# Paired operand loads with pre-ordered bf16 parts, max rows issued from the sync queue, and a smoother placement of the expert tiles

A Trainium2 kernel in raw Bass, reviewed for correctness before it was run.

## The reference

~~~python
import numpy as np
import jax
import jax.numpy as jnp
def _softmax(x, axis=-1):
    return jax.nn.softmax(x, axis=axis)
def _gelu(x):
    return jax.nn.gelu(x, approximate=True)
def _silu(x):
    return jax.nn.silu(x)
def _sigmoid(x):
    return jax.nn.sigmoid(x)
def _layernorm(x, axis=-1, eps=1e-05):
    m = jnp.mean(x, axis=axis, keepdims=True)
    v = jnp.var(x, axis=axis, keepdims=True)
    return (x - m) / jnp.sqrt(v + eps)
def _scatter_add(tgt, idx, src, axis=0):
    return tgt.at[idx].add(src)
def _segment_sum(src, seg, n):
    return jax.ops.segment_sum(src, seg, n)
kernel_name = 'mk_prb_d1_jaxref_r8_7f3f34'
def setup_inputs(seed: int=0):
    np.random.seed(seed)
    _w = jnp.asarray
    def _L0_attn_setup():
        import jax, jax.numpy as jnp
        import numpy as np
        D_MODEL = 128
        N_HEADS = 16
        N_GROUPS = 4
        D_K = D_MODEL // N_HEADS
        HEADS_PER_GROUP = N_HEADS // N_GROUPS
        def rope(x):
            s, d = (x.shape[1], x.shape[2])
            theta = 1.0 / 10000.0 ** (jnp.arange(d // 2, dtype=jnp.float32) / (d // 2))
            ang = jnp.arange(s, dtype=jnp.float32)[:, None] * theta[None, :]
            cos, sin = (jnp.cos(ang), jnp.sin(ang))
            xe, xo = (x[..., 0::2], x[..., 1::2])
            return jnp.concatenate([xe * cos - xo * sin, xe * sin + xo * cos], axis=-1)
        key = jax.random.key(seed)
        k1, k2, k3, k4, k5 = jax.random.split(key, 5)
        b, s = (1, 256)
        scale = 0.02
        X = jax.random.normal(k1, (b, s, D_MODEL), dtype=jnp.float32)
        W_q = jax.random.normal(k2, (D_MODEL, D_MODEL), dtype=jnp.float32) * scale
        W_k = jax.random.normal(k3, (N_GROUPS * D_K, D_MODEL), dtype=jnp.float32) * scale
        W_v = jax.random.normal(k4, (N_GROUPS * D_K, D_MODEL), dtype=jnp.float32) * scale
        W_o = jax.random.normal(k5, (D_MODEL, D_MODEL), dtype=jnp.float32) * scale
        return {'X': X, 'W_q': W_q, 'W_k': W_k, 'W_v': W_v, 'W_o': W_o}
    _L0_attn_in = _L0_attn_setup()
    def _L0_ffn_setup():
        import jax, jax.numpy as jnp
        import numpy as np
        B, S, D, F, E = (1, 128, 128, 512, 8)
        EPS = 1e-05
        def _sublayer(xs, g, b, W1e, b1e, W2e, b2e):
            mu = jnp.mean(xs, axis=-1, keepdims=True)
            var = jnp.mean(jnp.square(xs - mu), axis=-1, keepdims=True)
            h = (xs - mu) * jax.lax.rsqrt(var + EPS) * g + b
            return xs + jax.nn.relu(h @ W1e.T + b1e) @ W2e.T + b2e
        key = jax.random.key(seed)
        ks = jax.random.split(key, 4)
        x = jax.random.normal(ks[0], (B, S, D), jnp.float32)
        centroids = jax.random.normal(ks[1], (E, D), jnp.float32) * 0.1
        gamma = jnp.ones((E, D), jnp.float32)
        beta = jnp.zeros((E, D), jnp.float32)
        W1 = jax.random.normal(ks[2], (E, F, D), jnp.float32) * 0.02
        b1 = jnp.zeros((E, F), jnp.float32)
        W2 = jax.random.normal(ks[3], (E, D, F), jnp.float32) * 0.02
        b2 = jnp.zeros((E, D), jnp.float32)
        return {'x': x, 'centroids': centroids, 'gamma': gamma, 'beta': beta, 'W1': W1, 'b1': b1, 'W2': W2, 'b2': b2}
    _L0_ffn_in = _L0_ffn_setup()
    _d = {'L0_attn_X': _L0_attn_in['X'], 'L0_attn_W_q': _L0_attn_in['W_q'], 'L0_attn_W_k': _L0_attn_in['W_k'], 'L0_attn_W_v': _L0_attn_in['W_v'], 'L0_attn_W_o': _L0_attn_in['W_o'], 'L0_ffn_centroids': _L0_ffn_in['centroids'], 'L0_ffn_gamma': _L0_ffn_in['gamma'], 'L0_ffn_beta': _L0_ffn_in['beta'], 'L0_ffn_W1': _L0_ffn_in['W1'], 'L0_ffn_b1': _L0_ffn_in['b1'], 'L0_ffn_W2': _L0_ffn_in['W2'], 'L0_ffn_b2': _L0_ffn_in['b2']}
    _x0 = _d['L0_attn_X']
    _d['L0_attn_X'] = jax.random.normal(jax.random.fold_in(jax.random.key(seed), 1), (8, 512, 128), dtype=_x0.dtype)
    del _x0
    return _d
def reference(L0_attn_X, L0_attn_W_q, L0_attn_W_k, L0_attn_W_v, L0_attn_W_o, L0_ffn_centroids, L0_ffn_gamma, L0_ffn_beta, L0_ffn_W1, L0_ffn_b1, L0_ffn_W2, L0_ffn_b2):
    def _L0_attn_ref(X, W_q, W_k, W_v, W_o):
        import jax, jax.numpy as jnp
        import numpy as np
        D_MODEL = 128
        N_HEADS = 16
        N_GROUPS = 4
        D_K = D_MODEL // N_HEADS
        HEADS_PER_GROUP = N_HEADS // N_GROUPS
        def rope(x):
            s, d = (x.shape[1], x.shape[2])
            theta = 1.0 / 10000.0 ** (jnp.arange(d // 2, dtype=jnp.float32) / (d // 2))
            ang = jnp.arange(s, dtype=jnp.float32)[:, None] * theta[None, :]
            cos, sin = (jnp.cos(ang), jnp.sin(ang))
            xe, xo = (x[..., 0::2], x[..., 1::2])
            return jnp.concatenate([xe * cos - xo * sin, xe * sin + xo * cos], axis=-1)
        b, s, _ = X.shape
        Xr = rope(X)
        Q = (Xr @ W_q.T).reshape(b, s, N_HEADS, D_K).transpose(0, 2, 1, 3)
        K = (Xr @ W_k.T).reshape(b, s, N_GROUPS, D_K).transpose(0, 2, 1, 3)
        V = (Xr @ W_v.T).reshape(b, s, N_GROUPS, D_K).transpose(0, 2, 1, 3)
        Q = Q.reshape(b, N_GROUPS, HEADS_PER_GROUP, s, D_K)
        scores = jnp.einsum('bghsd,bgtd->bghst', Q, K) / jnp.sqrt(jnp.float32(D_K))
        mask = jnp.triu(jnp.ones((s, s), dtype=scores.dtype), k=1) * -1000000000.0
        attn = jax.nn.softmax(scores + mask, axis=-1)
        out = jnp.einsum('bghst,bgtd->bghsd', attn, V)
        out = out.reshape(b, N_HEADS, s, D_K).transpose(0, 2, 1, 3).reshape(b, s, D_MODEL)
        return out @ W_o.T
    def _L0_ffn_ref(x, centroids, gamma, beta, W1, b1, W2, b2):
        import jax, jax.numpy as jnp
        import numpy as np
        B, S, D, F, E = (1, 128, 128, 512, 8)
        EPS = 1e-05
        def _sublayer(xs, g, b, W1e, b1e, W2e, b2e):
            mu = jnp.mean(xs, axis=-1, keepdims=True)
            var = jnp.mean(jnp.square(xs - mu), axis=-1, keepdims=True)
            h = (xs - mu) * jax.lax.rsqrt(var + EPS) * g + b
            return xs + jax.nn.relu(h @ W1e.T + b1e) @ W2e.T + b2e
        feats = x.reshape(-1, x.shape[-1])
        scores = jax.lax.stop_gradient(feats @ centroids.T)
        expert = jnp.argmax(scores, axis=1)
        onehot = jax.nn.one_hot(expert, E, dtype=feats.dtype)
        alpha = jax.nn.sigmoid(jnp.sum(feats * centroids[expert], axis=-1, keepdims=True))
        ys = jax.vmap(_sublayer, in_axes=(None, 0, 0, 0, 0, 0, 0))(feats, gamma, beta, W1, b1, W2, b2)
        y = jnp.einsum('te,etd->td', onehot, ys)
        out = alpha * y + (1.0 - alpha) * feats
        return out.reshape(x.shape)
    x = L0_attn_X
    xn = _layernorm(x, axis=-1)
    x = x + _L0_attn_ref(xn, L0_attn_W_q, L0_attn_W_k, L0_attn_W_v, L0_attn_W_o) + _L0_ffn_ref(xn, L0_ffn_centroids, L0_ffn_gamma, L0_ffn_beta, L0_ffn_W1, L0_ffn_b1, L0_ffn_W2, L0_ffn_b2)
    return x
_drawn_inputs = setup_inputs
def setup_inputs(seed=0):
    import zlib
    import numpy as np
    out = dict(_drawn_inputs(seed))
    spreads = {'L0_ffn_gamma': (1.0, 0.6),
     'L0_ffn_beta': (0.0, 2.0),
     'L0_ffn_b1': (0.0, 0.618),
     'L0_ffn_b2': (0.0, 0.1)}
    factors = {'L0_attn_W_q': 8.0, 'L0_attn_W_k': 8.0, 'L0_attn_W_v': 8.0, 'L0_attn_W_o': 8.0}
    for name, (base, spread) in spreads.items():
        noise = np.random.default_rng([zlib.crc32(name.encode()), seed]).standard_normal(out[name].shape)
        drawn = base * np.exp(spread * noise) if base else spread * noise
        out[name] = jnp.asarray(drawn.astype(out[name].dtype))
    for name, factor in factors.items():
        out[name] = (out[name] * factor).astype(out[name].dtype)
    return out
~~~

## The kernel before

This version passed the check below.

Parts that the change does not touch are left out, as marked.

~~~python
from contextlib import ExitStack
import numpy as np
import concourse.bass as bass
from concourse import mybir
F32 = mybir.dt.float32
BF16 = mybir.dt.bfloat16
I32 = mybir.dt.int32
ALU = mybir.AluOpType
ACT = mybir.ActivationFunctionType
AX = mybir.AxisListType.X
P = 128
NB = 8
NI = 4
NK = NB * NI
S = 512
D = 128
NH = 16
NG = 4
NS = NB * NG
E = 8
F = 512
EPS = 1e-5
SCALE = 1.0 / float(np.sqrt(np.float32(8)))
NT = (NK * P + E * (P - 1)) // P
ROW = 1168
C_W1, C_W2, C_G, C_B, C_B1, C_B2 = 0, 512, 1024, 1025, 1026, 1040
K_ID, K_COS, K_SIN, K_EARLY = 0, 128, 384, 640
K_TRI, K_ONE, K_IE, K_IE8, K_J, K_T, K_P, K_Z, K_TOK, K_MASK = 640, 768, 896, 904, 912, 944, 984, 985, 1017, 1049
K_SEG = K_MASK + 512
KW = K_SEG + E * NK
XW = D + 4
C_TOK, C_RS = D, D + 1
NY = NK * P + NT * P
QRUNS = [(0, 3), (24, 2), (40, 1)]
KRUNS = [(0, 0, 3), (24, 1, 2), (40, 2, 1)]
QPART = [0, 1, 2, 0, 1, 0]
KPART = [0, 0, 0, 1, 1, 2]
ROWS = 48
ROWSM = 50
MXU = [(0, [(0, 3, 0)]), (1, [(0, 3, 0)]), (0, [(1, 3, 0)]), (1, [(1, 3, 0)]),
       (0, [(0, 2, 0), (0, 0, 384)]), (1, [(0, 2, 0), (0, 0, 384)]),
       (0, [(1, 2, 0), (1, 0, 384)]), (1, [(1, 2, 0), (1, 0, 384)]),
       (0, [(0, 1, 0), (1, 1, 256)]), (1, [(0, 1, 0), (1, 1, 256)])]
MXC = [0, 1, 2, 3, 4, 6, 8, 10, 12, 14, 16]
SCU = [(1, [(0, 1, 0, 0)]), (0, [(0, 1, 0, 0)]), (1, [(1, 1, 0, 0)]), (0, [(1, 1, 0, 0)]),
       (1, [(0, 1, 1, 0), (0, 1, 3, 384)]), (0, [(0, 1, 1, 0), (0, 1, 3, 384)]),
       (1, [(1, 1, 1, 0), (1, 1, 3, 384)]), (0, [(1, 1, 1, 0), (1, 1, 3, 384)]),
       (1, [(0, 2, 2, 0)]), (0, [(0, 2, 2, 0)])]
SCO = [512, 0, 1536, 1024, 2560, 2048, 3584, 3072, 4608, 4096]
NU = 10
CUTS = [(4, 0), (8, 1), (8, 3), (10, 2)]
CUT = [0, 1, 3, 2]
LAST = 2
W = 5
SO, PO, OO, HO = 12, 17, 20, 21
VO = [0, 1, 2, 1]
ROUTE = 12
STATS = {3: 1, 4: 2, 5: 4, 6: 5, 7: 6}
NORM = {1: 3, 2: 4, 3: 7, 4: 8, 5: 10, 6: 11, 7: 12}
ROPE = {1: 4, 2: 6, 3: 8, 4: 11, 5: 13, 6: 15, 7: 18}
XNT = {0: 0, 1: 1, 2: 3, 3: 4, 4: 6, 5: 7, 6: 9, 7: 10}
TURN = {1: 8, 2: 14, 3: 19, 4: 25, 5: 31, 6: 36, 7: 42}
SCAT = 20
TILES = 51
END = W * NS - 9
SE = {NS - 1: W * NS + 7}
VE, OE = [3, 5, 5, 5], 5
LATE = W * NS + 15
LAST_S = LATE + 2
HALVED = (5, 6)
BLANK = 4
INV = {1: (0, 1), 2: (1, 3), 3: (3, 5), 4: (5, NB)}
INVERTED = {b: i for i, (b0, b1) in INV.items() for b in range(b0, b1)}
def prob(h, j):
    o = 4096 + 512 * (h % 2) + 256 * (h // 2) if j == 2 else (2048 if j else 0) + 512 * h + (384 if j == 3 else 0)
    return o, S - j * P
def add(table, s, item):
    table.setdefault(s, []).append(item)
def plan():
    t = {k: {} for k in ("stats var inv norm fill rope xnT rsc xrT K Q V ops resid route counts weights scatter load xn in up dn out mx split sc mT "
                         "pv O od rc den dload mix wo Ot aT").split()}
    for n in range(NS):
        b, g = n // NG, n % NG
        so = SE.get(n, W * n + SO)
        for j in range(NU):
            add(t["mx"], W * n + j // 2, (n, j))
            add(t["sc"], so + j // 2, (n, j))
        add(t["split"], W * n + 4, n)
        add(t["mT"], W * n + 6, n)
        last = n == NS - 1
        for j in (0, 1, 3, 2):
            add(t["pv"], so + (VE[j] if last else PO - SO + VO[j]), (n, j))
        add(t["O"], so + (OE if last else OO - SO), n)
        if b < NB - 1:
            add(t["od"], W * n + HO, n)
            if g == NG - 1:
                for kind, after in (("rc", 3), ("den", 6), ("dload", 9), ("mix", 12), ("wo", 13)):
                    add(t[kind], W * n + HO + after, b)
        else:
            add(t["Ot"], so + (OE + 1 if last else HO - SO), n)
            if g == NG - 1:
                add(t["aT"], so + OE + 2, b)
                add(t["wo"], so + OE + 3, b)
    for b in range(3, NB):
        add(t["stats"], STATS[b], b)
    for i, s in ((3, 2), (4, 6), (5, 9)):
        add(t["var"], s, i)
    for i, s in ((2, 1), (3, 5), (4, 9), (5, 12)):
        add(t["inv"], s, i)
    for b in range(1, NB):
        add(t["norm"], NORM[b], b)
        add(t["rope"], ROPE[b], b)
        for kind, after in (("xrT", 0), ("K", 1), ("Q", 2), ("V", 3)):
            add(t[kind], TURN[b] + after, b)
    add(t["V"], 1, 0)
    for b in range(NB):
        add(t["xnT"], XNT[b], b)
        add(t["rsc"], XNT[b] + 1, b)
    for n in range(NG, NS):
        for par in range(2):
            add(t["ops"], W * n - 8 + par + (3 if n == NG else 0), (n, par))
    for i in range(13):
        add(t["route"], ROUTE + 2 * i // 3, i)
    add(t["counts"], ROUTE + 3, 0)
    for i in range(5):
        add(t["weights"], ROUTE + 9 + 6 * i, i)
    for i in range(3):
        add(t["load"], TILES - 3, i)
    for k in range(NK):
        add(t["scatter"], SCAT + k * 5 // 6, k)
    for b in range(NB):
        add(t["resid"], 4 * W * b + 26, b)
    cost = {"mx": 0.11, "sc": 0.11, "K": 0.2, "Q": 0.43, "wo": 0.8}
    for s in range(TILES):
        load = sum(c * len(t[kind].get(s, [])) for kind, c in cost.items())
        load += sum((0.85, 0.64, 0.43, 0.21)[j] for n, j in t["pv"].get(s, []))
        for i in range(round(max(0, 1.25 - load) / 0.22)):
            add(t["fill"], s, i)
    tiles(t)
    return t
def misc_uses(t, first, last):
    uses = []
    def use(kind, s, after, items):
        uses.extend((kind, i, s, s + after) for i in items)
    for s in range(first, last):
        for b in t["wo"].get(s, []):
            use("wo", s, 1 if b < NB - 1 else LAST_S, [b])
        use("mT", s, 0, t["mT"].get(s, []))
        use("xT", s, 0, t["in"].get(s, []))
        use("rsc", s, 0, t["rsc"].get(s, []))
        use("xnT", s, 0, t["xnT"].get(s, []))
        use("rt", s, 3, t["counts"].get(s, []))
        for kind, after in (("xrT", 0), ("K", 1), ("Q", 1), ("V", 0)):
            use(kind, s, after, t[kind].get(s, []))
        use("dn", s, 1, t["dn"].get(s, []))
        use("pv", s, OO - PO, [n for n, j in t["pv"].get(s, []) if j == 0 and n < NS - 1])
        use("pv", s, OE - VE[0], [n for n, j in t["pv"].get(s, []) if j == 0 and n == NS - 1])
        use("up", s, 1, t["up"].get(s, []))
        use("Ot", s, 1, t["Ot"].get(s, []))
        use("aT", s, 0, t["aT"].get(s, []))
        use("fill", s, 0, [s for i in t["fill"].get(s, []) if i == 0 and s >= SO])
    return uses
def assign(uses, patient):
    held, got = [(-9, None)] * 7, {}
    for kind, i, s, out in uses:
        free = [0, 1, 2] + [3] * (out < SO - 1) + [4, 5, 6] * (s > W * NS)
        m = min(free, key=lambda m: held[m][0])
        if held[m][0] >= s and kind == "fill":
            continue
        if held[m][0] >= s and not patient:
            return None
        got[kind, i] = (m, held[m][1])
        held[m] = (out, (kind, i))
    return got
def tiles(t):
    cost = {"up": 4, "dn": 4, "in": 1, "wo": 4, "Ot": 2, "aT": 2}
    def load(s):
        return (sum(c * len(t[kind].get(s, [])) for kind, c in cost.items())
                + sum((4, 3, 2, 1)[j] for n, j in t["pv"].get(s, [])))
    def place(kind, item, s):
        while True:
            add(t[kind], s, item)
            if load(s) <= 8 and assign(misc_uses(t, s - 6, s + 6), False):
                return s
            t[kind][s].pop()
            s += 1
    pace = (END - TILES) / NT
    turn, up, dn = TILES - 1, TILES - 2, TILES - 2
    out = [TILES - 9] * 5
    for i in range(NT + 1):
        if i < NT:
            turn = place("in", i, max(turn + 1, TILES + int(pace * i), out[i] + 5))
            add(t["xn"], turn - 2, i)
        if i > 0:
            dn = place("dn", i - 1, up + 3)
            add(t["out"], dn + 2, i - 1)
            out.append(dn + 2)
        if i < NT:
            up = place("up", i, max(turn + 1, up + 2))
PLAN = plan()
FIRST = [(kind, 0, -1, -1) for kind in ("xrT", "K", "Q")]
PLACE = assign(FIRST + misc_uses(PLAN, 0, LAST_S), True)
LENT = [use for use, (m, before) in PLACE.items() if m == 3 and use[0] != "fill"][-1]
def at(kind, section):
    return PLAN[kind].get(section, [])
def build(nc, X_d, wq_d, wkv_d, wo_d, cen_d, w0_d, tab_d, cst_d, pad_d, blank_d, out_d):
    with ExitStack() as ctx:
        def sb(name, shape, dt=F32):
            return ctx.enter_context(nc.sbuf_tensor(name, shape, dt))
        def ps(name, shape, dt=F32):
            return ctx.enter_context(nc.psum_tensor(name, shape, dt))
        def dram(name, shape, dt=F32):
            return nc.dram_tensor(name, shape, dt, kind="Internal").ap()
        def sem(name):
            return ctx.enter_context(nc.semaphore(name))
        xs_d = dram("xs_d", (NT * P, XW))
        ys_d = dram("ys_d", (NY, D))
        od = [dram(f"od{b}", (NG, P, S)) for b in range(NB)]
        rd = [dram(f"rd{b}", (P, 64)) for b in range(NB)]
        qd = [dram(f"qd{b}", (2, 3, 64, S), BF16) for b in range(NB)]
        kd = [dram(f"kd{b}", (3, 32, S), BF16) for b in range(NB)]
        cst = sb("cst", [P, KW])
        idf = cst[:, K_ID:K_ID + P]
        idb = sb("idb", [P, P], BF16)
        trib = sb("trib", [P, P], BF16)
        oneb = sb("oneb", [P, P], BF16)
        cosT = cst[:, K_COS:K_COS + 256].rearrange("p (i c) -> p i c", i=NI)
        sinT = cst[:, K_SIN:K_SIN + 256].rearrange("p (i c) -> p i c", i=NI)
        wq = sb("wq", [P, P])
        wkv = sb("wkv", [P, 64])
        wo = sb("wo", [P, P])
        cen = sb("cen", [P, E])
        sumc = sb("sumc", [P, E])
        w0 = sb("w0", [P, 3 * P + 4])
        KQ0 = sb("KQ0", [P, 3, S], BF16)
        warm = sb("warm", [P, S], BF16)
        X = sb("X", [P, NK, D])
# ... lines 238 to 241 left out
        xrT = sb("xrT", [P, S])
        qp = sb("qp", [P, 3, S], BF16)
        kp = sb("kp", [P, 3, P], BF16)
        qr = sb("qr", [P, S])
        kr = sb("kr", [P, P])
        Qop = sb("Qop", [P, 2, NH // 2, S], BF16)
        Kop = sb("Kop", [P, 2, NG, S], BF16)
        V = sb("V", [P, NK, NG, 32])
        PT = [sb(f"PT{i}", [P, NU * 512]) for i in range(2)]
# ... lines 251 to 254 left out
        nm = sb("nm", [P, 2, 2, 2, 2, NI], BF16)
        mT = sb("mT", [32, 2, P], BF16)
        O = sb("O", [P, 2, S])
        den = sb("den", [P, S])
# ... lines 259 to 280 left out
        MX = [ps(f"MX{i}", [P, 512]) for i in range(3)]
        SC = [ps(f"SC{i}", [P, 512]) for i in range(2)]
        MI = [ps(f"MI{i}", [P, 512]) for i in range(3)]
# ... lines 284 to 298 left out
        st_x, st_out = sem("st_x"), sem("st_out")
        ld_yg = [sem(f"ld_yg{b}") for b in range(NB)]
        p_xrT, p_K, p_Q, p_V, p_xnT, p_rsc = (sem(n) for n in ("p_xrT", "p_K", "p_Q", "p_V", "p_xnT", "p_rsc"))
        p_mx, p_sc, p_mT, p_pv, p_wo = (sem(n) for n in ("p_mx", "p_sc", "p_mT", "p_pv", "p_wo"))
        p_Ot, p_aT, p_rt, p_xT, p_up, p_dn = (sem(n) for n in ("p_Ot", "p_aT", "p_rt", "p_xT", "p_up", "p_dn"))
        v_bn, v_ag, v_var, v_rcp, v_rs, v_n0 = (sem(n) for n in ("v_bn", "v_ag", "v_var", "v_rcp", "v_rs", "v_n0"))
# ... lines 305 to 311 left out
        a_sqrt, a_con, a_xrT, a_k0, a_k1, a_q0, a_q1 = (sem(n) for n in (
            "a_sqrt", "a_con", "a_xrT", "a_k0", "a_k1", "a_q0", "a_q1"))
        a_n, a_xnT, a_ex, a_mT, a_O = (sem(n) for n in ("a_n", "a_xnT", "a_ex", "a_mT", "a_O"))
        a_al, a_h, a_aT = (sem(n) for n in ("a_al", "a_h", "a_aT"))
        g_fin, g_prod = sem("g_fin"), sem("g_prod")
        g_rope, g_mask, g_res, g_xt, g_tid = (sem(n) for n in ("g_rope", "g_mask", "g_res", "g_xt", "g_tid"))
        def bank(kind, i):
            m = PLACE[kind, i][0]
            return MI[m] if m < 3 else SC[1] if m == 3 else MX[m - 4]
        def emptied(kind, i):
            m, before = PLACE[kind, i]
            if before is None:
                return (v_mx, 16 * NS) if m >= 4 else None
            return read_out(*before)
        def read_out(was, j):
            if was in ("up",):
                return a_h, 4 * j + 4
            if was == "fill":
# ... lines 330 to 332 left out
            if was in ("Ot",):
                return v_att, j - (NS - NG) + 1
            return {"xrT": a_xrT, "K": v_kr, "Q": v_qr, "V": v_V, "xnT": a_xnT, "rsc": v_sc, "wo": v_acc, "mT": a_mT,
                    "rt": v_rtm, "xT": v_hT, "dn": v_y, "pv": a_O}[was], j + 1
        def normed(b):
            return (v_n0, 4) if b == 0 else (a_n, 4 * b)
        def roped(b):
            return (v_rope, 6) if b == 0 else (g_rope, 6 * b)
        scratch = PT[1][:, 0:3 * S].rearrange("p (a s) -> p a s", a=3)
        halves = PT[1][:, 3 * S:6 * S].bitcast(BF16).rearrange("p (k a s) -> p k a s", k=2, a=3)
        def keys(n, half, t0, t1):
            return KQ0[half, 0, t0:t1] if n == 0 else Kop[half, n // NG % 2, n % NG, t0:t1]
        def queries(n, half, r, m, t0, t1):
            return KQ0[half, 1 + r:1 + r + m, t0:t1] if n == 0 else Qop[half, n // NG % 2, 2 * (n % NG) + r:
                                                                        2 * (n % NG) + r + m, t0:t1]
        def scored(b, g):
            return NU * (NG * b + g) + NU
        def probs(n, j):
            return g_mask, 4 * n + CUT[j] + 1
        def loaded(n):
            return (ld_first, 192) if n < NG else (ld_op[n % 2], 192 * ((n - NG) // 2 + 1))
        def acted(t):
            return 16 * (t // 2 + 1)
        def sync_program(e):
            def load_x(b):
                e.dma_start(X[:, NI * b:NI * b + NI, :], X_d[b].rearrange("(i p) d -> p i d", p=P)).then_inc(l_x[b], 16)
            def load_pad(u):
                for par in range(2):
                    e.dma_start(Kop[64 * par + ROWS:64 * par + ROWSM, u, :, :].bitcast(F32).rearrange("p g s -> p (g s)"),
                                pad_d).then_inc(l_pad[u], 16)
            def store_k(b):
                e.wait_ge(v_k2, b + 1)
                for c in range(NI):
                    e.dma_start(kd[b].rearrange("a n t -> n a t")[:, :, c * P:c * P + P],
                                kp[32 * c:32 * c + 32, :, :]).then_inc(st_k, 16)
            def first_part(a):
                for r, part in enumerate(QPART):
                    if part == a:
                        for o in (0, 64):
                            e.dma_start(Qop[o + 8 * r:o + 8 * r + 8, 0, :, :], qp[o:o + 64, a, :]).then_inc(ld_first, 16)
            def store_q(b):
                e.wait_ge(v_q2, b + 1)
                for par in range(2):
                    e.dma_start(qd[b][par].rearrange("a n t -> n a t"),
                                qp[64 * par:64 * par + 64, :, :]).then_inc(st_q, 16)
            def operands(n, par):
                b, g, u = n // NG, n % NG, n // NG % 2
                o = 64 * par
                k = kd[b].rearrange("a (d g) t -> a d g t", d=8)
                q = qd[b][par].rearrange("a (d r) t -> (a d) r t", d=8)
                if par == 0:
                    if g == 0:
                        e.wait_ge(st_k, 64 * (b + 1))
                        e.wait_ge(st_q, 32 * b)
                    if n >= NG + 2:
                        e.wait_ge(p_mx, NU * (n - 2) + 1)
                    if b >= 2:
                        e.wait_ge(p_sc, scored(b - 2, g))
                for r, a, m in KRUNS:
                    e.dma_start(Kop[o + r:o + r + 8 * m, u, g, :],
                                k[a, :, g, :].unsqueeze(0).to_broadcast([m, 8, S])).then_inc(ld_op[n % 2], 16)
                for r, m in QRUNS:
                    e.dma_start(Qop[o + r:o + r + 8 * m, u, 2 * g:2 * g + 2, :],
                                q[0:8 * m, 2 * g:2 * g + 2, :]).then_inc(ld_op[n % 2], 16)
            def heads(n):
                b, g, u = n // NG, n % NG, n // NG % 2
                e.wait_ge(a_O, n + 1)
                e.dma_start(od[b][g], O[:, n % 2, :]).then_inc(st_o[n % 2], 16)
            def read_heads(b):
                u, n = b % 2, NG * b + NG - 1
                o = od[b].rearrange("g (h c) s -> (g h) c s", c=32)
                e.wait_ge(st_o[0], 16 * (n // 2 + 1))
                e.wait_ge(st_o[1], 16 * (n // 2 + 1))
                if b >= 1:
                    e.wait_ge(st_rd, 16 * b)
                e.dma_start(rc[:, :], o[:, 8, :].rearrange("k (j t) -> k j t", t=64)).then_inc(ld_rc, 16)
                if b >= 2:
                    e.wait_ge(p_wo, b - 1)
                e.dma_start(attT[:, u, :], o[:, 0:8, :]).then_inc(ld_att[u], 16)
# ... lines 412 to 414 left out
            def load_sums(b):
                e.wait_ge(st_rd, 16 * (b + 1))
                if b >= 1:
                    e.wait_ge(v_attn, b)
                src = rd[b].rearrange("(k j) t -> k (j t)", j=8).unsqueeze(1).to_broadcast([NH, 8, S])
                e.dma_start(den[:, :], src).then_inc(ld_den, 16)
            def load_tile(t):
# ... lines 422 to 429 left out
            for t, s in ((wkv, wkv_d), (wq, wq_d), (cen, cen_d), (wo, wo_d)):
                e.dma_start(t[:, :], s).then_inc(l_w, 16)
            for b in range(1, NB):
                load_x(b)
            e.dma_start(cst[:, K_EARLY:KW], cst_d[:, K_EARLY:KW]).then_inc(l_t, 16)
# ... lines 435 to 438 left out
            first_part(2)
            k0 = kd[0].rearrange("a (d g) t -> a d (g t)", d=8)
            ko = Kop[:, 0, :, :].rearrange("p g t -> p (g t)")
            e.wait_ge(st_k, 64)
            for o in (0, 64):
                for r, a, m in KRUNS:
                    e.dma_start(ko[o + r:o + r + 8 * m, :],
                                k0[a].unsqueeze(0).to_broadcast([m, 8, 4 * S])).then_inc(ld_first, 16)
            e.wait_ge(v_o, 1)
            for par in range(2):
                e.dma_start(KQ0[64 * par + ROWS:64 * par + ROWSM, 0, :].bitcast(F32),
                            pad_d[:, 0:S // 2]).then_inc(l_pad0, 16)
            load_pad(0)
            load_pad(1)
            for s in range(LATE):
# ... lines 454 to 457 left out
                for n in at("od", s):
                    heads(n)
                for b in at("rc", s):
                    read_heads(b)
                for b in at("den", s - 1):
                    store_sums(b)
                for b in at("dload", s):
                    load_sums(b)
                for t in at("in", s - 1):
                    if t + 3 < NT:
                        load_tile(t + 3)
                for t in at("load", s):
                    load_tile(t)
                for n, par in at("ops", s):
                    operands(n, par)
            e.wait_ge(st_y[0], acted(NT - 1))
            e.wait_ge(st_y[1], acted(NT - 2))
            e.wait_ge(g_res, NB)
            for b in HALVED + tuple(b for b in range(NB) if b not in HALVED):
                e.dma_start(xh[:, NI * b:NI * b + NI, 0:D],
                            ys_d[b * S:b * S + S, :].rearrange("(i p) d -> p i d", p=P)).then_inc(ld_yg[b], 16)
            for b in range(NB):
                if b in HALVED:
                    e.wait_ge(g_fin, HALVED.index(b) + 1)
                else:
                    e.wait_ge(v_fin, NI * (b + 1 - sum(c < b for c in HALVED)))
                e.dma_start(out_d[b].rearrange("(i p) d -> p i d", p=P),
                            X[:, NI * b:NI * b + NI, :]).then_inc(st_out, 16)
            e.wait_ge(st_out, 16 * NB)
            e.wait_ge(zx, 16)
        def tensor_program(e):
            def claim(kind, i):
                m = emptied(kind, i)
                if m is not None:
                    e.wait_ge(*m)
                return bank(kind, i)
            def turn_n(b):
                o = claim("xnT", b)
# ... lines 496 to 499 left out
            def router(b):
                o = claim("rsc", b)
                e.wait_ge(a_xnT, b + 1)
                if b == 0:
                    e.wait_ge(l_t, 16)
                    e.matmul(o[:, NI * E:NI * E + E], cst[:, K_ONE:K_ONE + P], cen[:, :], start=True, stop=True)
                for i in range(NI):
                    t = e.matmul(o[:, i * E:i * E + E], xnT[:, i * P:i * P + P], cen[:, :], start=True, stop=True)
                t.then_inc(p_rsc, 1)
            def turn_r(b):
# ... lines 510 to 514 left out
            def project_k(b):
                o = claim("K", b)
                e.wait_ge(a_xrT, b + 1)
                for c in range(NI):
                    t = e.matmul(o[32 * c:32 * c + 32, 0:P], wkv[:, 0:32], xrT[:, c * P:c * P + P], start=True, stop=True)
                t.then_inc(p_K, 1)
            def project_q(b):
                o = claim("Q", b)
                e.wait_ge(a_xrT, b + 1)
                e.matmul(o[:, :], wq[:, :], xrT[:, :], start=True, stop=True).then_inc(p_Q, 1)
            def project_v(b):
                o = claim("V", b)
# ... lines 527 to 556 left out
            def score_unit(n, j):
# ... lines 558 to 560 left out
                if j == 0:
                    e.wait_ge(ld_m[q], 32 * (n // 2 + 1))
                    if n == 0:
                        e.wait_ge(l_pad0, 32)
# ... lines 565 to 570 left out
                for r, m, i, o in blocks:
                    w = S - i * P
                    t = e.matmul(SC[k % 2][:, o:o + m * w].rearrange("p (h s) -> p h s", s=w),
                                 keys(n, half, i * P, i * P + P), queries(n, half, r, m, i * P, S),
                                 start=True, stop=True)
                t.then_inc(p_sc, 1)
            def value_unit(n, j):
                b, g, q = n // NG, n % NG, n % 2
# ... lines 579 to 611 left out
            def counts():
# ... lines 613 to 615 left out
                e.matmul(o[:, 0:256], trib[:, :], flat, start=True, stop=True)
                e.matmul(o[:, 256:512], oneb[:, :], flat, start=True, stop=True).then_inc(p_rt, 1)
            def tile_in(t):
                o = claim("xT", t)
# ... lines 620 to 637 left out
            def first_operands(x):
                if x == 0:
                    e.wait_ge(l_w0, 16)
                    e.wait_ge(a_xrT, 1)
                e.matmul(MX[x][:, :], w0[:, x * P:x * P + P], xrT[:, :], start=True, stop=True).then_inc(p_f, 1)
            def busy(o, m):
                for i in range(m):
# ... lines 645 to 700 left out
        def vector_program(e):
# ... lines 702 to 760 left out
            def rest_q(b):
                e.wait_ge(a_q0, b + 1)
                if b >= 1:
                    e.wait_ge(v_q2, b)
                e.tensor_tensor(qr[:, :], bank("Q", b)[:, :], qp[:, 0, :], ALU.subtract).then_inc(v_qr, 1)
            def last_q(b):
                e.wait_ge(a_q1, b + 1)
                e.tensor_tensor(qp[:, 2, :], qr[:, :], qp[:, 1, :], ALU.subtract).then_inc(v_q2, 1)
            def take_v(b):
                e.wait_ge(p_V, b + 1)
# ... lines 771 to 790 left out
            def max_unit(n, j):
# ... lines 792 to 796 left out
                for r, i, c in blocks:
                    w = (i + 1) * P
                    o = MX[k % 3][:, c:c + w]
                    e.tensor_tensor_reduce(o, o, cst[:, K_MASK + S - w:K_MASK + S], 1.0, -3e38, ALU.add, ALU.max,
                                           mx[:, q, par, r, i:i + 1]).then_inc(v_mx, 1)
            def split_max(n):
                q = n % 2
# ... lines 804 to 810 left out
            def divide(n):
# ... lines 812 to 818 left out
                e.tensor_tensor(att[:, :, 32 * g:32 * g + 32].rearrange("p i (h d) -> p i h d", h=4), v[:, :, :, 0:8],
                                rden[:, :, :].unsqueeze(3).to_broadcast([P, NI, 4, 8]), ALU.mult).then_inc(v_att, 1)
            def mix(b):
                u = b % 2
# ... lines 823 to 856 left out
            def route(i):
                if i == 0:
# ... lines 859 to 862 left out
                    e.wait_ge(v_cor, 1)
                    e.wait_ge(v_sc, NB)
                    e.tensor_tensor(sc[:, :, :], sc[:, :, :], eq[:, :, :], ALU.subtract).then_inc(v_cor, 1)
                elif i == 1:
# ... lines 867 to 896 left out
                elif i == 7:
                    e.wait_ge(v_rt, 6)
                    e.tensor_tensor(cmpn[:, :, :], incl[:, :, NK - 1].unsqueeze(2).to_broadcast([P, E, 32]),
                                    kc(K_J, 32).unsqueeze(1).to_broadcast([P, E, 32]), ALU.is_gt).then_inc(v_rt, 1)
                    e.wait_ge(v_rt, 7)
                    e.tensor_reduce(ntl[:, :], cmpn[:, :, :], AX, ALU.add).then_inc(v_rt, 1)
# ... lines 903 to 920 left out
                elif i == 11:
                    e.wait_ge(v_rt, 14)
                    e.tensor_copy(posi[:, :], posf[:, :]).then_inc(v_pos, 1)
                    e.tensor_tensor(cmpt[:, :, :], kc(K_T, NT).unsqueeze(2).to_broadcast([P, NT, E]),
                                    tend[:, :].unsqueeze(1).to_broadcast([P, NT, E]), ALU.is_ge).then_inc(v_rt, 1)
                elif i == 12:
                    e.wait_ge(v_rt, 15)
# ... lines 928 to 955 left out
            for s in range(LAST_S):
# ... lines 957 to 984 left out
                for b in at("wo", s - 1):
                    if b < NB - 1:
                        accumulate(b)
                for n in at("Ot", s - 1):
# ... lines 989 to 996 left out
                if s == LATE:
                    for b in range(NB - 1):
                        if b not in HALVED:
                            blend(b)
            accumulate(NB - 1)
            blend(NB - 1)
        def scalar_program(e):
            def norm(b):
# ... lines 1005 to 1015 left out
                if b >= 1:
                    e.wait_ge(p_V, b)
                    e.wait_ge(p_Q, b)
                e.activation(xrT[:, :], bank("xrT", b)[:, :], ACT.Copy).then_inc(a_xrT, 1)
            def first_k(b):
                e.wait_ge(p_K, b + 1)
                if b >= 1:
                    e.wait_ge(st_k, 64 * b)
                e.activation(kp[:, 0, :], bank("K", b)[:, 0:P], ACT.Copy).then_inc(a_k0, 1)
            def second_k(b):
                e.wait_ge(v_kr, b + 1)
                e.activation(kp[:, 1, :], kr[:, :], ACT.Copy).then_inc(a_k1, 1)
            def first_q(b):
                e.wait_ge(p_Q, b + 1)
                if b >= 1:
                    e.wait_ge(st_q, 32 * (b - 1))
                if b == 1:
                    e.wait_ge(*loaded(0))
                    e.wait_ge(ld_q0, 96)
                e.activation(qp[:, 0, :], bank("Q", b)[:, :], ACT.Copy).then_inc(a_q0, 1)
            def second_q(b):
                e.wait_ge(v_qr, b + 1)
                e.activation(qp[:, 1, :], qr[:, :], ACT.Copy).then_inc(a_q1, 1)
            def exp_unit(n, j):
                q, k = n % 2, NU * n + j
                e.wait_ge(p_sc, k + 1)
                if j == 0 and n >= 2:
                    e.wait_ge(p_pv, 4 * (n - 1))
                e.activation(PT[q][:, SCO[j]:SCO[j] + 512], SC[k % 2][:, :], ACT.Exp, scale=SCALE).then_inc(a_ex, 1)
            def take_max(n):
                q = n % 2
                e.wait_ge(p_mT, n + 1)
                if n >= 2:
                    e.wait_ge(ld_m[q], 32 * (n // 2))
                e.activation(mT[:, q, :], bank("mT", n)[:, :].bitcast(BF16)[0:32, 0:P], ACT.Copy).then_inc(a_mT, 1)
            def max_rows(n):
                b, g, u, q = n // NG, n % NG, n // NG % 2, n % 2
                e.wait_ge(a_mT, n + 1)
                if b >= 2:
                    e.wait_ge(p_sc, scored(b - 2, g))
                for par in range(2):
                    rows = queries(n, slice(64 * par + ROWS, 64 * par + ROWSM), 0, 2, 0, S)
                    e.dma_start(rows.rearrange("p r (i s) -> p (r i) s", s=P),
                                mT[16 * par:16 * par + 16, q, :]).then_inc(ld_m[q], 16)
            def take_heads(n):
                q = n % 2
                e.wait_ge(p_pv, 4 * n + 4)
                if 2 <= n < NS - NG + 2:
                    e.wait_ge(st_o[q], 16 * (n // 2))
                elif n >= 2:
                    e.wait_ge(p_Ot, n - 2 - (NS - NG) + 1)
                e.activation(O[:, q, :], bank("pv", n)[:, :], ACT.Copy).then_inc(a_O, 1)
            def relu(t):
                w = wt[t % 5]
                e.wait_ge(p_up, t + 1)
                if t >= 2:
                    e.wait_ge(p_dn, t - 1)
                for c in range(4):
                    e.activation(h1[:, t % 2, c, :], bank("up", t)[:, c * P:c * P + P], ACT.Relu,
                                 bias=w[:, C_B1 + c:C_B1 + c + 1]).then_inc(a_h, 1)
            def root(i):
                e.wait_ge(v_var, i)
                if i < 5:
                    ks = slice(NI * INV[i][0], NI * INV[i][1])
                    e.activation(rs1[:, ks], rs1[:, ks], ACT.Sqrt).then_inc(a_sqrt, 1)
                else:
                    e.activation(xh[:, :, C_RS], xh[:, :, C_RS], ACT.Sqrt).then_inc(a_sqrt, 1)
            def first_round(x):
# ... lines 1084 to 1102 left out
            for s in range(LAST_S):
                for i in at("var", s - 2):
                    root(i)
                if s == 2:
                    e.wait_ge(l_t, 16)
                    for t, k in ((idb, K_ID), (trib, K_TRI), (oneb, K_ONE)):
                        e.activation(t[:, :], cst[:, k:k + P], ACT.Copy).then_inc(a_con, 1)
                if s == BLANK:
                    e.dma_start(xs_d, blank_d).then_inc(zx, 16)
                for n, j in at("sc", s):
                    exp_unit(n, j)
                for n in at("mT", s):
                    take_max(n)
                for b in at("xnT", s):
                    take_n(b)
                for b in at("xrT", s):
                    take_r(b)
                for n in at("mT", s):
                    max_rows(n)
                for t in at("up", s - 1):
                    relu(t)
                for n in at("O", s):
                    take_heads(n)
                for b in at("norm", s):
                    norm(b)
                for b in at("K", s):
                    first_k(b)
                for b in at("K", s - 1):
                    second_k(b)
                for b in at("Q", s):
                    first_q(b)
                for b in at("Q", s - 1):
                    second_q(b)
                for b in at("aT", s):
# ... lines 1137 to 1142 left out
        def gpsimd_program(e):
            def rope(b):
# ... lines 1145 to 1149 left out
                if b == 1:
                    e.wait_ge(v_rope, 6)
                else:
                    e.wait_ge(g_rope, c)
                e.tensor_tensor(lo, xe, cosT, ALU.mult).then_inc(g_rope, 1)
# ... lines 1155 to 1162 left out
            def mask(n, units, j):
                o, w = (4096, 256) if j == 2 else (prob(0, j)[0], 512)
                o, w = o // P, w // P
                blk = PT[n % 2].rearrange("p (k s) -> p k s", s=P)[:, o:o + 3 * w + 1:w, :]
# ... lines 1167 to 1194 left out
            def blend(b):
                ks = slice(NI * b, NI * b + NI)
                y = xh[:, ks, 0:D]
                e.wait_ge(ld_yg[b], 16)
                e.tensor_tensor(y, y, alpha[:, ks].unsqueeze(2).to_broadcast([P, NI, D]), ALU.mult).then_inc(g_prod, 1)
                e.wait_ge(g_prod, HALVED.index(b) + 1)
                e.wait_ge(v_acc, b + 1)
# ... lines 1202 to 1214 left out
            for r, part in enumerate(QPART):
                if part == 0:
                    for o in (0, 64):
                        e.dma_start(Qop[o + 8 * r:o + 8 * r + 8, 0, :, :], qp[o:o + 64, 0, :]).then_inc(ld_q0, 16)
            for s in range(LAST_S):
                for n, j in at("sc", s):
# ... lines 1221 to 1243 left out
def kernel(**inputs):
# ... lines 1245 to 1300 left out
    args = [nc.dram_tensor(k, v.shape, mybir.dt.from_np(v.dtype), kind="ExternalInput").ap() for k, v in arrays.items()]
    out = nc.dram_tensor("out", (NB, S, D), F32, kind="ExternalOutput").ap()
# ... lines 1303 to 1306 left out
~~~

## The change

The change cuts and lengthens the DMAs that build the split-bf16 score operands. Queries are stored to DRAM already repeated in operand row order, so one transfer per half fetches all 48 query rows for two groups, and keys are also fetched for two groups at a time. The max-row DMAs move from the ScalarE queue to the sync queue. The expert-tile planner first looks for a lightly loaded section among three, and keeps `up` away from sections whose ReLU would meet the copy of the attention heads.

~~~diff
--- before.py
+++ after.py
@@ -30,12 +30,12 @@
 KW = K_SEG + E * NK
 XW = D + 4
 C_TOK, C_RS = D, D + 1
 NY = NK * P + NT * P
-QRUNS = [(0, 3), (24, 2), (40, 1)]
-KRUNS = [(0, 0, 3), (24, 1, 2), (40, 2, 1)]
-QPART = [0, 1, 2, 0, 1, 0]
-KPART = [0, 0, 0, 1, 1, 2]
+QRUNS = [(0, 0, 3, 2), (1, 1, 2, 2), (2, 5, 1, 1)]
+KRUNS = [(0, 2, 1), (8, 1, 2), (24, 0, 3)]
+QPART = [0, 1, 0, 1, 0, 2]
+KPART = [2, 1, 1, 0, 0, 0]
 ROWS = 48
 ROWSM = 50
 MXU = [(0, [(0, 3, 0)]), (1, [(0, 3, 0)]), (0, [(1, 3, 0)]), (1, [(1, 3, 0)]),
        (0, [(0, 2, 0), (0, 0, 384)]), (1, [(0, 2, 0), (0, 0, 384)]),
@@ -115,9 +115,9 @@
     add(t["V"], 1, 0)
     for b in range(NB):
         add(t["xnT"], XNT[b], b)
         add(t["rsc"], XNT[b] + 1, b)
-    for n in range(NG, NS):
+    for n in range(NG, NS, 2):
         for par in range(2):
             add(t["ops"], W * n - 8 + par + (3 if n == NG else 0), (n, par))
     for i in range(13):
         add(t["route"], ROUTE + 2 * i // 3, i)
@@ -177,14 +177,15 @@
     def load(s):
         return (sum(c * len(t[kind].get(s, [])) for kind, c in cost.items())
                 + sum((4, 3, 2, 1)[j] for n, j in t["pv"].get(s, [])))
     def place(kind, item, s):
-        while True:
-            add(t[kind], s, item)
-            if load(s) <= 8 and assign(misc_uses(t, s - 6, s + 6), False):
-                return s
-            t[kind][s].pop()
-            s += 1
+        for full, reach in ((6, 3), (8, 99)):
+            for c in range(s, s + reach):
+                add(t[kind], c, item)
+                if (load(c) <= full and not (kind == "up" and t["O"].get(c + 1))
+                        and assign(misc_uses(t, c - 6, c + 6), False)):
+                    return c
+                t[kind][c].pop()
     pace = (END - TILES) / NT
     turn, up, dn = TILES - 1, TILES - 2, TILES - 2
     out = [TILES - 9] * 5
     for i in range(NT + 1):
@@ -216,9 +217,9 @@
         xs_d = dram("xs_d", (NT * P, XW))
         ys_d = dram("ys_d", (NY, D))
         od = [dram(f"od{b}", (NG, P, S)) for b in range(NB)]
         rd = [dram(f"rd{b}", (P, 64)) for b in range(NB)]
-        qd = [dram(f"qd{b}", (2, 3, 64, S), BF16) for b in range(NB)]
+        qd = [dram(f"qd{b}", (len(QPART), P, S), BF16) for b in range(NB)]
         kd = [dram(f"kd{b}", (3, 32, S), BF16) for b in range(NB)]
         cst = sb("cst", [P, KW])
         idf = cst[:, K_ID:K_ID + P]
         idb = sb("idb", [P, P], BF16)
@@ -349,9 +350,9 @@
             return NU * (NG * b + g) + NU
         def probs(n, j):
             return g_mask, 4 * n + CUT[j] + 1
         def loaded(n):
-            return (ld_first, 192) if n < NG else (ld_op[n % 2], 192 * ((n - NG) // 2 + 1))
+            return (ld_first, 192) if n < NG else (ld_op[n // 2 % 2], 128 * (n // NG))
         def acted(t):
             return 16 * (t // 2 + 1)
         def sync_program(e):
             def load_x(b):
@@ -371,30 +372,38 @@
                         for o in (0, 64):
                             e.dma_start(Qop[o + 8 * r:o + 8 * r + 8, 0, :, :], qp[o:o + 64, a, :]).then_inc(ld_first, 16)
             def store_q(b):
                 e.wait_ge(v_q2, b + 1)
-                for par in range(2):
-                    e.dma_start(qd[b][par].rearrange("a n t -> n a t"),
-                                qp[64 * par:64 * par + 64, :, :]).then_inc(st_q, 16)
+                for a, r, m, step in QRUNS:
+                    e.dma_start(qd[b][r:r + step * (m - 1) + 1:step].rearrange("m n t -> n m t"),
+                                qp[:, a, :].unsqueeze(1).to_broadcast([P, m, S])).then_inc(st_q, 16)
             def operands(n, par):
                 b, g, u = n // NG, n % NG, n // NG % 2
-                o = 64 * par
-                k = kd[b].rearrange("a (d g) t -> a d g t", d=8)
-                q = qd[b][par].rearrange("a (d r) t -> (a d) r t", d=8)
+                o, done = 64 * par, ld_op[n // 2 % 2]
+                k = kd[b].rearrange("a (d g) t -> a d (g t)", d=8)[:, :, g * S:(g + 2) * S]
+                q = qd[b].rearrange("m (o d r) t -> o m d (r t)", o=2, d=8)
                 if par == 0:
                     if g == 0:
                         e.wait_ge(st_k, 64 * (b + 1))
-                        e.wait_ge(st_q, 32 * b)
+                        e.wait_ge(st_q, 48 * b)
                     if n >= NG + 2:
                         e.wait_ge(p_mx, NU * (n - 2) + 1)
                     if b >= 2:
-                        e.wait_ge(p_sc, scored(b - 2, g))
+                        e.wait_ge(p_sc, scored(b - 2, g + 1))
                 for r, a, m in KRUNS:
-                    e.dma_start(Kop[o + r:o + r + 8 * m, u, g, :],
-                                k[a, :, g, :].unsqueeze(0).to_broadcast([m, 8, S])).then_inc(ld_op[n % 2], 16)
-                for r, m in QRUNS:
-                    e.dma_start(Qop[o + r:o + r + 8 * m, u, 2 * g:2 * g + 2, :],
-                                q[0:8 * m, 2 * g:2 * g + 2, :]).then_inc(ld_op[n % 2], 16)
+                    e.dma_start(Kop[o + r:o + r + 8 * m, u, g:g + 2, :].rearrange("p g t -> p (g t)"),
+                                k[a].unsqueeze(0).to_broadcast([m, 8, 2 * S])).then_inc(done, 16)
+                e.dma_start(Qop[o:o + ROWS, u, 2 * g:2 * g + 4, :].rearrange("p r t -> p (r t)"),
+                            q[par, :, :, 2 * g * S:(2 * g + 4) * S]).then_inc(done, 16)
+            def max_rows(n):
+                b, g, u, q = n // NG, n % NG, n // NG % 2, n % 2
+                e.wait_ge(a_mT, n + 1)
+                if b >= 2:
+                    e.wait_ge(p_sc, scored(b - 2, g))
+                for par in range(2):
+                    rows = queries(n, slice(64 * par + ROWS, 64 * par + ROWSM), 0, 2, 0, S)
+                    e.dma_start(rows.rearrange("p r (i s) -> p (r i) s", s=P),
+                                mT[16 * par:16 * par + 16, q, :]).then_inc(ld_m[q], 16)
             def heads(n):
                 b, g, u = n // NG, n % NG, n // NG % 2
                 e.wait_ge(a_O, n + 1)
                 e.dma_start(od[b][g], O[:, n % 2, :]).then_inc(st_o[n % 2], 16)
@@ -469,8 +478,10 @@
                 for t in at("load", s):
                     load_tile(t)
                 for n, par in at("ops", s):
                     operands(n, par)
+                for n in at("mT", s):
+                    max_rows(n)
             e.wait_ge(st_y[0], acted(NT - 1))
             e.wait_ge(st_y[1], acted(NT - 2))
             e.wait_ge(g_res, NB)
             for b in HALVED + tuple(b for b in range(NB) if b not in HALVED):
@@ -1027,9 +1038,9 @@
                 e.activation(kp[:, 1, :], kr[:, :], ACT.Copy).then_inc(a_k1, 1)
             def first_q(b):
                 e.wait_ge(p_Q, b + 1)
                 if b >= 1:
-                    e.wait_ge(st_q, 32 * (b - 1))
+                    e.wait_ge(st_q, 48 * (b - 1))
                 if b == 1:
                     e.wait_ge(*loaded(0))
                     e.wait_ge(ld_q0, 96)
                 e.activation(qp[:, 0, :], bank("Q", b)[:, :], ACT.Copy).then_inc(a_q0, 1)
@@ -1047,17 +1058,8 @@
                 e.wait_ge(p_mT, n + 1)
                 if n >= 2:
                     e.wait_ge(ld_m[q], 32 * (n // 2))
                 e.activation(mT[:, q, :], bank("mT", n)[:, :].bitcast(BF16)[0:32, 0:P], ACT.Copy).then_inc(a_mT, 1)
-            def max_rows(n):
-                b, g, u, q = n // NG, n % NG, n // NG % 2, n % 2
-                e.wait_ge(a_mT, n + 1)
-                if b >= 2:
-                    e.wait_ge(p_sc, scored(b - 2, g))
-                for par in range(2):
-                    rows = queries(n, slice(64 * par + ROWS, 64 * par + ROWSM), 0, 2, 0, S)
-                    e.dma_start(rows.rearrange("p r (i s) -> p (r i) s", s=P),
-                                mT[16 * par:16 * par + 16, q, :]).then_inc(ld_m[q], 16)
             def take_heads(n):
                 q = n % 2
                 e.wait_ge(p_pv, 4 * n + 4)
                 if 2 <= n < NS - NG + 2:
@@ -1116,10 +1118,8 @@
                 for b in at("xnT", s):
                     take_n(b)
                 for b in at("xrT", s):
                     take_r(b)
-                for n in at("mT", s):
-                    max_rows(n)
                 for t in at("up", s - 1):
                     relu(t)
                 for n in at("O", s):
                     take_heads(n)
~~~

## The check

The check is the build for the chip, then a run in the instruction-level simulator with its race detector on. The run must end, and the outputs must be finite and agree with the reference within bounds. The ways it can end:

A. it passes
B. a data race: two accesses to the same memory (SBUF, PSUM or DRAM) that nothing orders, a PSUM bank conflict among them
C. a semaphore race: a wait that different increments can meet, or an increment or clear that is not ordered with a wait and can change what the wait sees
D. deadlock or hang: instructions wait on each other for ever, whether the build finds the cycle, the simulator stops, or the run times out
E. NaN or inf turns up in an output or on the way
F. wrong values: finite, but they differ from the reference by more than the check allows
G. a read of memory that was never written or still holds another tile's data, or an access out of bounds
H. the build refuses the kernel: no space, an operand or instruction that the hardware rules do not allow, or a check of the builder such as low-precision accumulation
I. the chip stops the program with an error

## The review, before the run

**Part order.** The new `QPART` and `KPART` form the pairs (0,2), (1,1), (0,1), (1,0), (0,0), (2,0). This is the same set of six products as before. `KRUNS` covers rows 0–7, 8–23 and 24–47 with parts 2, 1, 0. `QRUNS` puts part 0 in slots 0, 2, 4, part 1 in 1, 3 and part 2 in 5. The Q load walks `m`, then `d`, giving row 8m+d with heads 2g..2g+3. Safe.

**st_q.** Three DMAs add 48 per batch. Both visible waits became `48 * b` and `48 * (b - 1)`. `qd[b]` is separate for each batch, and the strided slots are disjoint. Safe.

**ld_first and ld_q0.** Parts 1 and 2 give 4+2 DMAs and the keys 6, so 192. Part 0 gives 6, so 96. Both are unchanged.

**ld_op.** Each half issues 3+1 DMAs, so a pair adds 128. Pairs alternate between the two semaphores, and `128 * (n // NG)` fits: n=4..7 wait for 128, n=8..11 for 256. A reused semaphore is two pairs old. The wait `p_mx, NU * (n - 2) + 1` proves that the earlier count was consumed. Safe.

**Reuse of Kop and Qop.** The pair overwrites groups g and g+1 of batch b-2, and the wait is now `scored(b - 2, g + 1)`. That score ends near section 5n-18, before the load at 5n-8. Safe.

**max_rows on sync.** `a_mT` orders the read of `mT`, and `take_max` waits for `ld_m` before overwriting. Issue is at 5n+6 and use at 5n+12, so ordinary sync waits have six sections of slack. Rows 48–49 are disjoint from the operand rows.

**Tile placement, the least trusted place.** The table is computed at build time and must end inside the engines' loops, `for s in range(LAST_S)` with LAST_S = 177. The blend of most batches comes at LATE = 175. Nothing in `place` enforces either bound.

Base load by section mod 5 is 4 at residues 2 and 3 (`pv`), 2 at residue 4, and 0 at residues 0 and 1. `wo` adds 4 at 69, 89, and so on. `pv` or `mT` always holds one of the three MI banks, so two remain, or one under `wo`.

With limit 6, a cost-4 item fits only at residues 4, 0 and 1, one per section. `up` is also barred from residue 4, because `t["O"]` sits at residue 0.

Working it through from i=0:
- `up` lands at 52, 56, 60, 62, 66, 68, 72, 76, 80, 82, 86, 88, 92.
- `in(6)` is 67 and `in(12)` is 87. The state before each is identical apart from +20, and the pace term no longer binds.
- `out[i] + 5` and the `up` spacing hold the rate at six tiles per 20 sections.

The old first-fit rule gives seven per 20: `up(6)` = 68, `up(13)` = 88, `up(38)` near 160. It finishes around 166, in time.

At the new rate `up(30)` = 152. Extra banks appear after section 160, but the tail still runs on:
- `up(35)` = 168, `up(36)` = 170, `up(37)` = 175.
- `dn(37)` must be at least 178, and `up(38)` at least 177, since each `up` is two sections after the last and 176 is unreachable.
- `out(38)` is near 182.

NT is 39, so tiles 37 and 38 are needed. Their later stages lie beyond section 176, where no engine looks. `at("up", s - 1)` in ScalarE reaches only 175, so `relu(38)` is never emitted.

Sync ends with `e.wait_ge(st_y[0], acted(NT - 1))`, which needs 16·20 = 320 including tile 38. That store is never issued. VectorE also stops at LATE in `blend`, waiting for `ld_yg`, which follows that sync wait. Nothing breaks the cycle.

The build itself should succeed: `place` always finds a slot, and `PLACE` covers every use that is emitted.

Numerics do not change but for the order of the sum: the same products are summed.

Chances: A 9%, B 3%, C 2%, D 81%, E 1%, F 2%, G 1%, H 1%, I 0%.

Forecast: D

## The result

The version deadlocked.

~~~text
DeadlockException: Deadlock detected!
simulate(): machine quiescent with 34 timeline(s) still parked — deadlock:
  core 0 I-2410: parked on DeviceAcquire { device: Engine { engine: PE, component: WAIT_STAGE }, role: OTHER, parts: DeviceParts { mask: 65535, mode: 0 } }
  core 0 I-2410: parked on SemWait { wait: SyncWait { sync_type: semaphore, id: 192, ant_name: Some("v_mx"), wait_mode: sem_ge_imm, wait_value: Some(252), wait_reg: None }, receive_overhead_ns: 29 }
  core 0 I-2412: parked on DeviceAcquire { device: Engine { engine: PE, component: WAIT_STAGE }, role: OTHER, parts: DeviceParts { mask: 65535, mode: 0 } }
  core 0 I-2413: parked on DeviceAcquire { device: Engine { engine: PE, component: WAIT_STAGE }, role: OTHER, parts: DeviceParts { mask: 65535, mode: 0 } }
  core 0 I-2415: parked on DeviceAcquire { device: Engine { engine: PE, component: WAIT_STAGE }, role: OTHER, parts: DeviceParts { mask: 65535, mode: 0 } }
  core 0 I-2417: parked on DeviceAcquire { device: Engine { engine: PE, component: WAIT_STAGE }, role: OTHER, parts: DeviceParts { mask: 65535, mode: 0 } }
  core 0 I-2418: parked on DeviceAcquire { device: Engine { engine: PE, component: WAIT_STAGE }, role: OTHER, parts: DeviceParts { mask: 65535, mode: 0 } }
  core 0 I-2420: parked on DeviceAcquire { device: Engine { engine: PE, component: WAIT_STAGE }, role: OTHER, parts: DeviceParts { mask: 65535, mode: 0 } }
  core 0 I-383: parked on SemWait { wait: SyncWait { sync_type: semaphore, id: 221, ant_name: Some("a_O"), wait_mode: sem_ge_imm, wait_value: Some(13), wait_reg: None }, receive_overhead_ns: 0 }
  core 0 I-5140: parked on SemWait { wait: SyncWait { sync_type: semaphore, id: 175, ant_name: Some("p_up"), wait_mode: sem_ge_imm, wait_value: Some(9), wait_reg: None }, receive_overhead_ns: 7 }
  core 0 I-5142: parked on DeviceAcquire { device: Engine { engine: DVE, component: WAIT_STAGE }, role: OTHER, parts: DeviceParts { mask: 65535, mode: 0 } }
  core 0 I-5143: parked on DeviceAcquire { device: Engine { engine: DVE, component: WAIT_STAGE }, role: OTHER, parts: DeviceParts { mask: 65535, mode: 0 } }
  core 0 I-5145: parked on DeviceAcquire { device: Engine { engine: DVE, component: WAIT_STAGE }, role: OTHER, parts: DeviceParts { mask: 65535, mode: 0 } }
  core 0 I-5146: parked on DeviceAcquire { device: Engine { engine: DVE, component: WAIT_STAGE }, role: OTHER, parts: DeviceParts { mask: 65535, mode: 0 } }
  core 0 I-5148: parked on DeviceAcquire { device: Engine { engine: DVE, component: WAIT_STAGE }, role: OTHER, parts: DeviceParts { mask: 65535, mode: 0 } }
[cut]
~~~

## The repair

A later version passed the same check. Against the failing version:

~~~diff
--- before.py
+++ after.py
@@ -56,18 +56,19 @@
 VO = [0, 1, 2, 1]
 ROUTE = 12
 STATS = {3: 1, 4: 2, 5: 4, 6: 5, 7: 6}
 NORM = {1: 3, 2: 4, 3: 7, 4: 8, 5: 10, 6: 11, 7: 12}
 ROPE = {1: 4, 2: 6, 3: 8, 4: 11, 5: 13, 6: 15, 7: 18}
 XNT = {0: 0, 1: 1, 2: 3, 3: 4, 4: 6, 5: 7, 6: 9, 7: 10}
 TURN = {1: 8, 2: 14, 3: 19, 4: 25, 5: 31, 6: 36, 7: 42}
 SCAT = 20
 TILES = 51
+REACH, LATER = 3, 3
 END = W * NS - 9
 SE = {NS - 1: W * NS + 7}
 VE, OE = [3, 5, 5, 5], 5
 LATE = W * NS + 15
 LAST_S = LATE + 2
 HALVED = (5, 6)
 BLANK = 4
 INV = {1: (0, 1), 2: (1, 3), 3: (3, 5), 4: (5, NB)}
 INVERTED = {b: i for i, (b0, b1) in INV.items() for b in range(b0, b1)}
@@ -167,43 +168,54 @@
         m = min(free, key=lambda m: held[m][0])
         if held[m][0] >= s and kind == "fill":
             continue
         if held[m][0] >= s and not patient:
             return None
         got[kind, i] = (m, held[m][1])
         held[m] = (out, (kind, i))
     return got
 def tiles(t):
-    cost = {"up": 4, "dn": 4, "in": 1, "wo": 4, "Ot": 2, "aT": 2}
-    def load(s):
-        return (sum(c * len(t[kind].get(s, [])) for kind, c in cost.items())
-                + sum((4, 3, 2, 1)[j] for n, j in t["pv"].get(s, [])))
+    array = {"mx": 2, "sc": 1, "up": 11, "dn": 11, "in": 3, "wo": 11, "Ot": 5, "aT": 5, "mT": 2, "K": 10, "Q": 10, "V": 10, "xrT": 5}
+    scalar = {"sc": 6, "O": 6, "mT": 3, "K": 3, "Q": 6, "xrT": 6}
+    vector = {"mx": 7, "in": 4, "split": 4, "mix": 8, "K": 3, "Q": 7}
+    def loads(s):
+        return (sum(c * len(t[kind].get(s, [])) for kind, c in array.items())
+                + sum((10, 8, 6, 3)[j] for n, j in t["pv"].get(s, [])),
+                sum(c * len(t[kind].get(s, [])) for kind, c in scalar.items()) + 12 * len(t["up"].get(s - 1, [])),
+                sum(c * len(t[kind].get(s, [])) for kind, c in vector.items())
+                + 3 * len(t["dn"].get(s - 1, [])) + 7 * len(t["wo"].get(s - 1, [])))
     def place(kind, item, s):
-        for full, reach in ((6, 3), (8, 99)):
-            for c in range(s, s + reach):
-                add(t[kind], c, item)
-                if (load(c) <= full and not (kind == "up" and t["O"].get(c + 1))
-                        and assign(misc_uses(t, c - 6, c + 6), False)):
-                    return c
-                t[kind][c].pop()
+        best = None
+        for c in range(s, s + 99):
+            add(t[kind], c, item)
+            if max(loads(c)) <= 30 and assign(misc_uses(t, c - 6, c + 6), False):
+                cost = sum(max(0, x - 24) for x in loads(c) + loads(c + 1)) + LATER * (c - s)
+                if best is None or cost < best[0]:
+                    best = cost, c
+            t[kind][c].pop()
+            if best and c >= s + REACH:
+                break
+        add(t[kind], best[1], item)
+        return best[1]
     pace = (END - TILES) / NT
     turn, up, dn = TILES - 1, TILES - 2, TILES - 2
-    out = [TILES - 9] * 5
+    out, ups = [TILES - 9] * 5, [TILES - 9] * 2
     for i in range(NT + 1):
         if i < NT:
-            turn = place("in", i, max(turn + 1, TILES + int(pace * i), out[i] + 5))
+            turn = place("in", i, max(turn + 1, TILES + int(pace * i), out[i] + 5, ups[i] + 1))
             add(t["xn"], turn - 2, i)
         if i > 0:
-            dn = place("dn", i - 1, up + 3)
+            dn = place("dn", i - 1, up + 2)
             add(t["out"], dn + 2, i - 1)
             out.append(dn + 2)
         if i < NT:
             up = place("up", i, max(turn + 1, up + 2))
+            ups.append(up)
 PLAN = plan()
 FIRST = [(kind, 0, -1, -1) for kind in ("xrT", "K", "Q")]
 PLACE = assign(FIRST + misc_uses(PLAN, 0, LAST_S), True)
 LENT = [use for use, (m, before) in PLACE.items() if m == 3 and use[0] != "fill"][-1]
 def at(kind, section):
     return PLAN[kind].get(section, [])
 def build(nc, X_d, wq_d, wkv_d, wo_d, cen_d, w0_d, tab_d, cst_d, pad_d, blank_d, out_d):
     with ExitStack() as ctx:
         def sb(name, shape, dt=F32):
~~~

## Which parts matter

Each of these was run through the same check:

- only the part of the repair at lines 65 to 65 (from `END = W * NS - 9`) of the failing version: deadlocked, as before
- the repair without its part at lines 201 to 201 (from `PLAN = plan()`) of the failing version: was refused by the build ("IndexError: list index out of range /   line 212, in <module>: PLAN = plan() /   line 140, in plan: tiles(t)")

## Why

**The fault.** `place` now moves an `up` to a later section, but nothing keeps `in` from running too far ahead of `up`. The failing bound on `in` is `max(turn + 1, TILES + int(pace * i), out[i] + 5)`. Its only tie to an earlier `up` is through `out[i]`, which belongs to the tile five before.

Working the new rule by hand gives:

| tile | 0 | 1 | 2 | 3 | 4 | 5 | 6 | 7 | 8 | 9 | 10 |
|---|---|---|---|---|---|---|---|---|---|---|---|
| `in` | 51 | 53 | 57 | 58 | 61 | 63 | 67 | 73 | 74 | 77 | 78 |
| `up` | 52 | 56 | 60 | 62 | 66 | 68 | 72 | 76 | 80 | 82 | |

Two steps decide it.
- `up(8)` may start at 78. Section 78 carries 4 of `pv`, so `up` would make 8, above 6. Section 79 is barred because `O` lies at 80. So it lands at 80.
- `in(10)` may start at max(78, 76, 73 + 5) = 78. It costs 1 and fits there.

Tile 10 is the first whose `in` precedes the `up` of two tiles before it. For every earlier tile, `in(i)` is later than `up(i-2)`.

**The message.** The repair's list `ups`, seeded with two entries, makes `ups[i]` the `up` of tile i-2. That suggests two buffers for the transposed tile, whose copy signals `v_hT`. The copy for tile 10 must then wait for `up(8)`, which is `p_up` 9, the value in the message. The declaration and the wait are in lines left out. That I-5140 is this VectorE copy is inferred from its number, next to the parked DVE instructions; `relu(8)` on ScalarE waits for the same value, but in section 81.

The other value is 252 = 16·15 + 12, and 12 is `MXC[8]`. It means max units (15,0) to (15,7) are done. With three banks in `MX[k % 3]`, the unit that needs this is (16,0), the first of section 80.

In the order of issue, as the sections and the message give it (the TensorE loop and part of the VectorE loop are left out):
- VectorE has max unit (15,6), then the tile 10 copy, then max unit (15,7). Both max units belong to section 78. The copy's place between them follows from the two values, since TensorE could only reach (16,0) after (15,6).
- TensorE has `in(10)` in section 78, then unit (16,0), then `up(8)`, both in section 80. That the unit comes first follows from the message: TensorE is parked at the unit while `p_up` 9 is unmet.

VectorE holds (15,7) behind a copy that waits for `up(8)`. TensorE holds `up(8)` behind a unit that waits for (15,7). Neither can move. Sync's wait on `a_O` 13 is `heads(12)` in section 81, and fits as a consequence: ScalarE's section 80 first needs score units (13,6) and (13,7), which TensorE had presumably not issued.

**The repair.** The term `ups[i] + 1`, with `ups.append(up)`, places each `in` at least one section after the `up` of two tiles before. This removes the cycle from the emitted order; it mends this ordering and hides nothing from the checker.

The rest retunes placement: the `array`, `scalar` and `vector` costs, the search with `REACH` and `LATER`, and `dn` at `up + 2`. The constants alone deadlocked as before. Removing the `append` only made `ups[i]` run off its list, which shows the list is consulted but does not test the bound by itself.

The `QRUNS`, `KRUNS`, `st_q`, `ld_op` and `max_rows` changes stay in the passing version.

**Not settled.** The failing version with only the `ups` bound was not run, nor was the new cost model without it. The run stopped at section 80, so it says nothing of whether the last tiles would also have overrun the loops.

## On a chip

Very probably the chip would hang too: two engines wait on semaphores that only each other's later instructions can raise. This rests on the code order above and on the Trainium skill: its page "Debugging Trainium Hangs" names an unsatisfiable set of semaphore waits as a cause, and its PSUM page says VectorE's queue is strict FIFO and matmuls run in program order. No chip run is shown.

## The review in hindsight

The letter was right and the planner was rightly named as the least trusted place, but the cycle was a different one. The review argued that the last tiles fall past section 176; the run stopped near section 80, and no run shown confirms or refutes the tail.

Its list "`up` lands at 52, 56, 60, 62, 66, 68, 72, 76, 80" was correct and already held the decisive number. What fell short, though its rate agrees with a hand count, is "`out[i] + 5` and the `up` spacing hold the rate": it used the bounds on `in` only to find a rate, and did not ask whether they also protect every buffer between `in` and `up`. The column of `in` beside the column of `up` would have shown `in(10)` = 78 ahead of `up(8)` = 80. The visible `max(turn + 1, TILES + int(pace * i), out[i] + 5)` ties `in` to `up` only through `out[i]`, five tiles back.

The number of buffers and VectorE's wait on `p_up` stand in lines left out, so the exact cycle could only be suspected. That `in(10)` comes before `up(8)`, as no earlier tile's `in` does with the `up` two tiles before, could be seen.

## What to carry to other kernels

When a planner's placement rule changes, write out the section of each producer and consumer, and check every buffer reuse distance against the new order, not only the load and the end of the schedule. A reuse distance that nothing in the planner enforces can hold by the old placement alone. If a stage waits for the consumer two items back, the planner should state that bound explicitly, because engines that work in program order can turn a wrong section order into a deadlock.
